# GCN residual layernorm: finer first-strip loads, double-buffered symmetric sum, PE warm-up and re-spaced transposes

A Trainium2 kernel in raw Bass, reviewed for correctness before it was run.

## The reference

~~~python
import numpy as np
import jax
import jax.numpy as jnp
def _softmax(x, axis=-1):
    return jax.nn.softmax(x, axis=axis)
def _gelu(x):
    return jax.nn.gelu(x, approximate=True)
def _silu(x):
    return jax.nn.silu(x)
def _sigmoid(x):
    return jax.nn.sigmoid(x)
def _layernorm(x, axis=-1, eps=1e-05):
    m = jnp.mean(x, axis=axis, keepdims=True)
    v = jnp.var(x, axis=axis, keepdims=True)
    return (x - m) / jnp.sqrt(v + eps)
def _scatter_add(tgt, idx, src, axis=0):
    return tgt.at[idx].add(src)
def _segment_sum(src, seg, n):
    return jax.ops.segment_sum(src, seg, n)
kernel_name = 'mk_adj_resnorm_d1_adj_r2_5c7c2e'
def setup_inputs(seed: int=0):
    np.random.seed(seed)
    _w = jnp.asarray
    def _rec_inputs():
        import jax
        import jax.numpy as jnp
        _gk = jax.random.key(seed)
        x = 7.22e-05 + 1 * jax.random.normal(jax.random.fold_in(_gk, 1), (1354, 512), jnp.float32)
        _a = jax.random.bernoulli(jax.random.fold_in(_gk, 2), 0.0014771, (1354, 1354))
        _a = jnp.logical_or(_a, jnp.swapaxes(_a, -1, -2))
        _a = jnp.logical_or(_a, jnp.eye(1354, dtype=bool))
        _af = _a.astype(jnp.float32)
        _d = jnp.maximum(_af.sum(-1), 1.0) ** (-0.5)
        _af = _af * _d[..., :, None] * _d[..., None, :]
        adj = _af
        return (x, adj)
    x, adj = _rec_inputs()
    def _L0_gnn_setup():
        import jax, jax.numpy as jnp
        import numpy as np
        N = 4096
        D = 512
        def adjacent_mat(adj):
            adj = adj + jnp.eye(adj.shape[0], dtype=adj.dtype)
            deg = jnp.sum(adj, axis=1)
            dinv = jnp.where(deg > 0, deg ** (-0.5), 0.0).astype(adj.dtype)
            return dinv[:, None] * adj * dinv[None, :]
        key = jax.random.key(seed)
        k1, k2 = jax.random.split(key)
        x = jax.random.normal(k1, (N, D), dtype=jnp.float32)
        Coefficient2 = 1e-08 * jnp.ones((N, N), dtype=jnp.float32)
        A = jax.random.uniform(k2, (N, N), dtype=jnp.float32)
        return {'x': x, 'Coefficient2': Coefficient2, 'A': A}
    _L0_gnn_all = _L0_gnn_setup()
    _L0_gnn_in = {k: v for k, v in _L0_gnn_all.items() if k in ()}
    del _L0_gnn_all
    return {'x': x, 'adj': adj}
def reference(x, adj):
    import jax
    import jax.numpy as jnp
    def _L0_gnn_ref(x, Coefficient2, A):
        import jax, jax.numpy as jnp
        import numpy as np
        N = 4096
        D = 512
        def adjacent_mat(adj):
            adj = adj + jnp.eye(adj.shape[0], dtype=adj.dtype)
            deg = jnp.sum(adj, axis=1)
            dinv = jnp.where(deg > 0, deg ** (-0.5), 0.0).astype(adj.dtype)
            return dinv[:, None] * adj * dinv[None, :]
        A_c = jax.lax.stop_gradient(A)
        adj = adjacent_mat((A_c + A_c.T) * 0.5)
        y = Coefficient2 @ adj
        y = y @ x
        return y
    x = _layernorm(x + _L0_gnn_ref(x, adj, adj), axis=-1)
    return x
_drawn_inputs = setup_inputs
def setup_inputs(seed=0):
    import zlib
    import numpy as np
    out = dict(_drawn_inputs(seed))
    spreads = {}
    factors = {}
    for name, (base, spread) in spreads.items():
        noise = np.random.default_rng([zlib.crc32(name.encode()), seed]).standard_normal(out[name].shape)
        drawn = base * np.exp(spread * noise) if base else spread * noise
        out[name] = jnp.asarray(drawn.astype(out[name].dtype))
    for name, factor in factors.items():
        out[name] = (out[name] * factor).astype(out[name].dtype)
    return out
~~~

## The kernel before

This version passed the check below.

~~~python
import concourse.bass as bass
from concourse import mybir
from contextlib import ExitStack
def gcn_residual_layernorm_kernel(nc: bass.Bass, x: bass.AP, adj: bass.AP, out: bass.AP):
    fp32 = mybir.dt.float32
    f32r = mybir.dt.float32r
    ALU = mybir.AluOpType
    ACT = mybir.ActivationFunctionType
    P = 128
    N, D = x.shape
    NT = (N + P - 1) // P
    TAIL = N - (NT - 1) * P
    FULL = NT - 1
    G1 = 6
    G2 = NT - G1
    SW = G1 * P
    NBANK = 8
    TRB = (6, 7)
    NSPLIT = 4
    NX = 4
    EPS = 1e-5
    TINY = 1.17549435e-38
    TR = 4
    def rows(t):
        return TAIL if t == NT - 1 else P
    def bank2(m):
        return (6, 7, 0, 1, 2)[m - G1]
    def bank3(i):
        return (3 + i) % NBANK
    chunks = []
    chunks_after = []
    rowchunks_after = []
    for k in range(NT):
        for i in range(k, NT, TR):
            chunks.append(("row", k, i, min(i + TR, NT)))
        rowchunks_after.append(len(chunks))
        for i in range(k + 1, NT, TR):
            chunks.append(("col", k, i, min(i + TR, NT)))
        chunks_after.append(len(chunks))
    def step_chunks(k):
        return range(chunks_after[k - 1] if k else 0, chunks_after[k])
    N1, N2 = NT, 2 * NT
    NN = N2 + 2 * NT
    def split_half(n):
        i, h = divmod(n - N2, 2)
        return i, (0, G1) if h == 0 else (G1, NT)
    ctx = ExitStack()
    with ctx:
        def sb(name, shape, dt=fp32):
            return ctx.enter_context(nc.sbuf_tensor(name, shape, dt))
        def sem(name):
            return ctx.enter_context(nc.semaphore(name))
        A = sb("A", [P, NT, N])
        AT = sb("AT", [P, NT, N])
        w_hi = sb("w_hi", [P, NSPLIT, SW], f32r)
        w_lo = sb("w_lo", [P, NSPLIT, SW], f32r)
        v_hi = sb("v_hi", [P, NT, D], f32r)
        v_lo = sb("v_lo", [P, NT, D], f32r)
        xs = sb("xs", [P, NX, D])
        ident = sb("ident", [P, P])
        ident2 = sb("ident2", [P, P])
        deg2 = sb("deg2", [P, NT])
        degc = sb("degc", [P, NT])
        power = sb("power", [P, NT])
        dinv = sb("dinv", [P, NT])
        dinvh = sb("dinvh", [P, NT])
        mhalf = sb("mhalf", [P, 1])
        stats = sb("stats", [P, NT, 6])
        mv = sb("mv", [P, NT, 2])
        veps = sb("veps", [P, NT])
        rstd = sb("rstd", [P, NT])
        bank = [ctx.enter_context(nc.psum_tensor(f"bank{b}", [P, 512], fp32)) for b in range(NBANK)]
        strip_here = [sem(f"strip_here{k}") for k in range(NT)]
        tail_here = sem("tail_here")
        x_here = [sem(f"x_here{s}") for s in range(NX)]
        consts = sem("consts")
        fills = sem("fills")
        tr_done = sem("tr_done")
        tr_out = sem("tr_out")
        diag_done = sem("diag_done")
        s_done = sem("s_done")
        degc_done = sem("degc_done")
        pow_done = sem("pow_done")
        dinv_done = sem("dinv_done")
        hi_done = sem("hi_done")
        lo_done = sem("lo_done")
        z_hi = sem("z_hi")
        z_lo = sem("z_lo")
        mm_done = sem("mm_done")
        acc_done = sem("acc_done")
        dinvh_done = sem("dinvh_done")
        u_raw = sem("u_raw")
        u_hi = sem("u_hi")
        u_lo = sem("u_lo")
        res_done = sem("res_done")
        st_done = sem("st_done")
        ag_done = sem("ag_done")
        ve_done = sem("ve_done")
        rs_done = sem("rs_done")
        ln_done = sem("ln_done")
        out_done = [sem(f"out_done{s}") for s in range(NX)]
        block = ctx.enter_context(nc.Block())
        def wait_acc(eng, m):
            if m == G1 - 1:
                eng.wait_ge(mm_done, N1)
            elif m == NT - 1:
                eng.wait_ge(mm_done, N2)
            else:
                eng.wait_ge(acc_done, m + 1 if m < G1 else m)
        @block.sync
        def _(sp):
            def load_x(n):
                t = n % NT
                if n >= NX:
                    if n - NX < NT:
                        sp.wait_ge(z_hi, n - NX + 1)
                        sp.wait_ge(z_lo, n - NX + 1)
                    else:
                        j = n - NX - NT
                        sp.wait_ge(out_done[(n - NX) % NX], 16 * ((j // NX) + 1))
                sp.dma_start(xs[:rows(t), n % NX, :], x[t * P:t * P + rows(t), :]).then_inc(x_here[n % NX], 16)
            for k in range(NT):
                r, c = k * P, (k + 1) * P
                if k < FULL:
                    sp.dma_start(A[:, k, r:N], adj[r:c, r:N]).then_inc(strip_here[k], 16)
                if k + 1 < FULL:
                    sp.dma_start(A[:, k + 1:FULL, r:c],
                                 adj[c:FULL * P, r:c].rearrange("(t p) c -> p t c", p=P)).then_inc(strip_here[k], 16)
                if k == 0:
                    sp.dma_start(A[0:64, FULL, :], adj[FULL * P:FULL * P + 64, :]).then_inc(tail_here, 16)
                    sp.dma_start(A[64:TAIL, FULL, :], adj[FULL * P + 64:N, :]).then_inc(tail_here, 16)
                load_x(k)
            for n in range(NT, NT + NX):
                load_x(n)
            for i in range(NT):
                s = (NT + i) % NX
                sp.wait_ge(ln_done, i + 1)
                sp.dma_start(out[i * P:i * P + rows(i), :], xs[:rows(i), s, :]).then_inc(out_done[s], 16)
                if i + NX < NT:
                    load_x(NT + i + NX)
            for s in range(NX):
                sp.wait_ge(out_done[s], 16 * sum((NT + i) % NX == s for i in range(NT)))
        @block.gpsimd
        def _(pool):
            nc.gpsimd.memset(ident[:], 0.0).then_inc(fills, 1)
            nc.gpsimd.memset(ident2[:], 0.0).then_inc(fills, 1)
            pool.wait_ge(fills, 2)
            nc.gpsimd.affine_select(out=ident[:], in_=ident[:], compare_op=ALU.not_equal, fill=1.0, base=0,
                                    pattern=[[-1, P]], channel_multiplier=1).then_inc(consts, 1)
            nc.gpsimd.affine_select(out=ident2[:], in_=ident2[:], compare_op=ALU.not_equal, fill=2.0, base=0,
                                    pattern=[[-1, P]], channel_multiplier=1).then_inc(consts, 1)
            nc.gpsimd.memset(mhalf[:], -0.5).then_inc(consts, 1)
            pool.wait_ge(consts, 3)
            nc.gpsimd.memset(AT[64:P, FULL, :], 0.0).then_inc(consts, 1)
            pool.wait_ge(consts, 4)
            for k in range(NT):
                p, r = rows(k), k * P
                pool.wait_ge(tr_done, (chunks_after[k - 1] if k else 0) + 1)
                nc.gpsimd.tensor_tensor(A[:p, k, r:r + p], A[:p, k, r:r + p], ident2[:p, :p],
                                        ALU.add).then_inc(diag_done, 1)
                pool.wait_ge(degc_done, k + 1)
                nc.gpsimd.tensor_tensor(power[:p, k:k + 1], degc[:p, k:k + 1], mhalf[:p, :],
                                        ALU.pow).then_inc(pow_done, 1)
            for i in range(NT):
                p = rows(i)
                pool.wait_ge(ve_done, i + 1)
                nc.gpsimd.tensor_tensor(rstd[:p, i:i + 1], veps[:p, i:i + 1], mhalf[:p, :],
                                        ALU.pow).then_inc(rs_done, 1)
        def split_source(n):
            if n < N1:
                return A[:rows(n), n, 0:SW], rows(n), SW
            if n < N2:
                k = n - N1
                return A[:rows(k), k, SW:N], rows(k), N - SW
            i, (k0, k1) = split_half(n)
            return AT[:, k0:k1, i * P:i * P + rows(i)], P, (k1 - k0) * rows(i)
        def slot(w, n):
            src, p, width = split_source(n)
            dst = w[:p, n % NSPLIT, 0:width]
            if n >= N2:
                dst = dst.rearrange("p (k c) -> p k c", c=rows(split_half(n)[0]))
            return dst
        @block.scalar
        def _(act):
            def hi(n):
                if n < N1:
                    act.wait_ge(s_done, n + 1)
                if n >= NSPLIT:
                    act.wait_ge(mm_done, n - NSPLIT + 1)
                nc.scalar.activation(slot(w_hi, n), split_source(n)[0], ACT.Copy).then_inc(hi_done, 1)
            def u_high(m):
                act.wait_ge(mm_done, N1 + m + 1)
                if m < G1:
                    act.wait_ge(u_raw, m + 1)
                    nc.scalar.activation(v_hi[:, m, :], A[:, m, 0:D], ACT.Copy).then_inc(u_hi, 1)
                else:
                    p = rows(m)
                    wait_acc(act, m)
                    nc.scalar.activation(v_hi[:p, m, :], bank[bank2(m)][:p, :], ACT.Copy,
                                         scale=dinvh[:p, m:m + 1]).then_inc(u_hi, 1)
            act.wait_ge(consts, 4)
            for k in range(NT):
                for c in step_chunks(k):
                    kind, _, i0, i1 = chunks[c]
                    act.wait_ge(tr_done, c + 1)
                    src = bank[TRB[c % 2]]
                    if kind == "row":
                        w = min(i1 * P, N) - i0 * P
                        nc.scalar.activation(AT[:rows(k), k, i0 * P:i0 * P + w], src[:rows(k), 0:w],
                                             ACT.Copy).then_inc(tr_out, 1)
                        continue
                    r = rows(k)
                    full = min(i1, FULL)
                    if full > i0:
                        ins = nc.scalar.activation(AT[:, i0:full, k * P:(k + 1) * P],
                                                   src[:, 0:(full - i0) * P].rearrange("p (t c) -> p t c", c=P),
                                                   ACT.Copy)
                    if i1 == NT:
                        ins = nc.scalar.activation(AT[:TAIL, FULL, k * P:(k + 1) * P],
                                                   src[:TAIL, (FULL - i0) * P:(NT - i0) * P], ACT.Copy)
                    ins.then_inc(tr_out, 1)
                hi(k)
                p = rows(k)
                act.wait_ge(dinv_done, k + 1)
                act.wait_ge(x_here[k % NX], 16 * (k // NX + 1))
                nc.scalar.activation(v_hi[:p, k, :], xs[:p, k % NX, :], ACT.Copy,
                                     scale=dinv[:p, k:k + 1]).then_inc(z_hi, 1)
            for n in range(N1, N1 + 3):
                hi(n)
            act.wait_ge(dinvh_done, NT)
            for m in range(G1):
                wait_acc(act, m)
                nc.scalar.activation(A[:, m, 0:D], bank[m][:, :], ACT.Copy,
                                     scale=dinvh[:, m:m + 1]).then_inc(u_raw, 1)
            hi(N1 + 3)
            for n in range(N1 + 4, N2 + 3):
                hi(n)
                if n - N1 - 4 < G1:
                    u_high(n - N1 - 4)
            for m in range(G1, NT):
                u_high(m)
            for n in range(N2 + 3, NN):
                hi(n)
        @block.vector
        def _(dve):
            def lo(n):
                dve.wait_ge(hi_done, n + 1)
                if n >= NSPLIT:
                    dve.wait_ge(mm_done, n - NSPLIT + 1)
                nc.vector.tensor_tensor(slot(w_lo, n), split_source(n)[0], slot(w_hi, n).bitcast(fp32),
                                        ALU.subtract).then_inc(lo_done, 1)
            def u_low(m):
                p = rows(m)
                dve.wait_ge(u_hi, m + 1)
                if m < G1:
                    nc.vector.tensor_tensor(v_lo[:, m, :], A[:, m, 0:D], v_hi[:, m, :].bitcast(fp32),
                                            ALU.subtract).then_inc(u_lo, 1)
                else:
                    nc.vector.scalar_tensor_tensor(v_lo[:p, m, :], bank[bank2(m)][:p, :], dinvh[:p, m:m + 1],
                                                   v_hi[:p, m, :].bitcast(fp32), ALU.mult,
                                                   ALU.subtract).then_inc(u_lo, 1)
            def finish(i):
                p, s = rows(i), (NT + i) % NX
                dve.wait_ge(mm_done, N2 + 2 * i + 2)
                dve.wait_ge(x_here[s], 16 * ((NT + i) // NX + 1))
                nc.vector.tensor_tensor(xs[:p, s, :], bank[bank3(i)][:p, :], xs[:p, s, :],
                                        ALU.add).then_inc(res_done, 1)
                dve.wait_ge(res_done, i + 1)
                nc.vector.bn_stats(stats[:p, i, :], xs[:p, s, :]).then_inc(st_done, 1)
                dve.wait_ge(st_done, i + 1)
                nc.vector.bn_aggr(mv[:p, i, :], stats[:p, i, :]).then_inc(ag_done, 1)
                dve.wait_ge(ag_done, i + 1)
                nc.vector.tensor_scalar(veps[:p, i:i + 1], mv[:p, i, 1:2], EPS, None, ALU.add).then_inc(ve_done, 1)
                dve.wait_ge(rs_done, i + 1)
                nc.vector.tensor_scalar(xs[:p, s, :], xs[:p, s, :], mv[:p, i, 0:1], rstd[:p, i:i + 1],
                                        ALU.subtract, ALU.mult).then_inc(ln_done, 1)
            for k in range(NT):
                p = rows(k)
                dve.wait_ge(tr_out, rowchunks_after[k])
                dve.wait_ge(diag_done, k + 1)
                dve.wait_ge(tr_done, chunks_after[k])
                nc.vector.scalar_tensor_tensor(A[:p, k, :], A[:p, k, :], 1.0, AT[:p, k, :], ALU.mult, ALU.add,
                                               accum_out=deg2[:p, k:k + 1]).then_inc(s_done, 1)
                dve.wait_ge(s_done, k + 1)
                nc.vector.tensor_scalar(degc[:p, k:k + 1], deg2[:p, k:k + 1], 0.5, TINY, ALU.mult,
                                        ALU.max).then_inc(degc_done, 1)
                lo(k)
                dve.wait_ge(pow_done, k + 1)
                nc.vector.scalar_tensor_tensor(dinv[:p, k:k + 1], deg2[:p, k:k + 1], 0.0, power[:p, k:k + 1],
                                               ALU.is_gt, ALU.mult).then_inc(dinv_done, 1)
                dve.wait_ge(z_hi, k + 1)
                nc.vector.scalar_tensor_tensor(v_lo[:p, k, :], xs[:p, k % NX, :], dinv[:p, k:k + 1],
                                               v_hi[:p, k, :].bitcast(fp32), ALU.mult, ALU.subtract).then_inc(z_lo, 1)
                nc.vector.tensor_scalar(dinvh[:p, k:k + 1], dinv[:p, k:k + 1], 0.5, None,
                                        ALU.mult).then_inc(dinvh_done, 1)
            dve.wait_ge(dinvh_done, NT)
            for n in range(N1, N1 + 4):
                lo(n)
            for n in range(N1 + 4, N2 + 3):
                lo(n)
                if n - N1 - 4 < G1:
                    u_low(n - N1 - 4)
            for m in range(G1, NT):
                u_low(m)
            done = 0
            for n in range(N2 + 3, NN):
                lo(n)
                if (n - N2) % 2 == 0:
                    finish(done)
                    done += 1
            while done < NT:
                finish(done)
                done += 1
        @block.tensor
        def _(pe):
            def transposes(c):
                kind, k, i0, i1 = chunks[c]
                if c >= 2:
                    pe.wait_ge(tr_out, c - 1)
                dst = bank[TRB[c % 2]]
                for i in range(i0, i1):
                    at = (i - i0) * P
                    if kind == "row":
                        src, p, w = A[:rows(i), i, k * P:k * P + rows(k)], rows(k), rows(i)
                    else:
                        src, p, w = A[:rows(k), k, i * P:i * P + rows(i)], rows(i), rows(k)
                    last = nc.tensor.transpose(dst[:p, at:at + w], src, ident[:w, :w])
                last.then_inc(tr_done, 1)
            def product(n, dst, col, k, first, last):
                p, m = rows(k), dst.shape[0]
                hi = w_hi[:p, n % NSPLIT, col:col + m]
                lo = w_lo[:p, n % NSPLIT, col:col + m]
                nc.tensor.matmul(dst, lo, v_hi[:p, k, :], start=first, stop=False)
                nc.tensor.matmul(dst, hi, v_lo[:p, k, :], start=False, stop=False)
                return nc.tensor.matmul(dst, hi, v_hi[:p, k, :], start=False, stop=last)
            def step_transposes(k):
                if k < FULL:
                    pe.wait_ge(strip_here[k], 32 if k + 1 < FULL else 16)
                return list(step_chunks(k))
            pe.wait_ge(consts, 1)
            for k in range(2):
                todo = step_transposes(k)
                if k == 0:
                    pe.wait_ge(tail_here, 32)
                for c in todo:
                    transposes(c)
            for k in range(NT):
                todo = step_transposes(k + 2) if k + 2 < NT else []
                pe.wait_ge(hi_done, k + 1)
                pe.wait_ge(lo_done, k + 1)
                pe.wait_ge(z_hi, k + 1)
                pe.wait_ge(z_lo, k + 1)
                for m in range(G1):
                    if todo:
                        transposes(todo.pop(0))
                    ins = product(k, bank[m][:, :], m * P, k, k == 0, k == NT - 1)
                    if k == NT - 1 and m < G1 - 1:
                        ins.then_inc(acc_done, 1)
                ins.then_inc(mm_done, 1)
            for k in range(NT):
                n = N1 + k
                pe.wait_ge(hi_done, n + 1)
                pe.wait_ge(lo_done, n + 1)
                for m in range(G1, NT):
                    if k == 0:
                        if bank2(m) in TRB:
                            pe.wait_ge(tr_out, len(chunks))
                        else:
                            pe.wait_ge(u_raw, bank2(m) + 1)
                    ins = product(n, bank[bank2(m)][:rows(m), :], (m - G1) * P, k, k == 0, k == NT - 1)
                    if k == NT - 1 and m < NT - 1:
                        ins.then_inc(acc_done, 1)
                ins.then_inc(mm_done, 1)
            for n in range(N2, NN):
                i, (k0, k1) = split_half(n)
                pe.wait_ge(hi_done, n + 1)
                pe.wait_ge(lo_done, n + 1)
                if k0 == 0:
                    if bank3(i) in (3, 4, 5) and i < NBANK:
                        pe.wait_ge(u_raw, bank3(i) + 1)
                    elif i < NBANK:
                        pe.wait_ge(u_lo, NT)
                    else:
                        pe.wait_ge(res_done, i - NBANK + 1)
                for k in range(k0, k1):
                    if i == 0:
                        pe.wait_ge(u_lo, k + 1)
                    ins = product(n, bank[bank3(i)][:rows(i), :], (k - k0) * rows(i), k, k == 0, k == NT - 1)
                ins.then_inc(mm_done, 1)
_INS = ["x", "adj"]
def kernel(**inputs):
    import numpy as _np
    import concourse.bacc as _bacc
    from concourse import mybir as _mybir
    from concourse.bass_utils import run_bass_kernel_spmd as _run
    nc = _bacc.Bacc("TRN2", target_bir_lowering=False, num_devices=1)
    arrays, args = {}, []
    for name in _INS:
        a = _np.ascontiguousarray(inputs[name])
        arrays[f"in_{name}"] = a
        args.append(nc.dram_tensor(f"in_{name}", a.shape, _mybir.dt.from_np(a.dtype), kind="ExternalInput").ap())
    shape = inputs["x"].shape
    args.append(nc.dram_tensor("out", shape, _mybir.dt.from_np(_np.dtype("float32")), kind="ExternalOutput").ap())
    gcn_residual_layernorm_kernel(nc, *args)
    r = _run(nc, [arrays], core_ids=[0])
    return r.results[0]["out"]
~~~

## The change

The change shortens the start of the kernel and spreads the transposes over the first product pass. Strip 0 arrives in smaller DMAs with their own semaphores, and twelve warm-up matmuls keep TensorE busy while they land. The sum A + Aᵀ goes in two halves into a ping-pong buffer `S`, so the high split can begin after the first half, and GpSimd copies the second half back into `A` for the second pass. All transposes after step 0 form one queue, and one chunk is issued before each product group from slot `TR_SLOT` onward.

~~~diff
--- before.py
+++ after.py
@@ -18,8 +18,10 @@
     TRB = (6, 7)
     NSPLIT = 4
     NX = 4
     EPS = 1e-5
+    WARM = 12
+    TR_SLOT = 2
     TINY = 1.17549435e-38
     TR = 4
     def rows(t):
         return TAIL if t == NT - 1 else P
@@ -30,10 +32,11 @@
     chunks = []
     chunks_after = []
     rowchunks_after = []
     for k in range(NT):
-        for i in range(k, NT, TR):
-            chunks.append(("row", k, i, min(i + TR, NT)))
+        cuts = sorted({*range(k, NT, TR)} if k else {*range(0, G1, TR), *range(G1, NT, TR)}) + [NT]
+        for i0, i1 in zip(cuts, cuts[1:]):
+            chunks.append(("row", k, i0, i1))
         rowchunks_after.append(len(chunks))
         for i in range(k + 1, NT, TR):
             chunks.append(("col", k, i, min(i + TR, NT)))
         chunks_after.append(len(chunks))
@@ -50,16 +53,18 @@
             return ctx.enter_context(nc.sbuf_tensor(name, shape, dt))
         def sem(name):
             return ctx.enter_context(nc.semaphore(name))
         A = sb("A", [P, NT, N])
+        S = sb("S", [P, 2, N])
         AT = sb("AT", [P, NT, N])
         w_hi = sb("w_hi", [P, NSPLIT, SW], f32r)
         w_lo = sb("w_lo", [P, NSPLIT, SW], f32r)
         v_hi = sb("v_hi", [P, NT, D], f32r)
         v_lo = sb("v_lo", [P, NT, D], f32r)
         xs = sb("xs", [P, NX, D])
         ident = sb("ident", [P, P])
         ident2 = sb("ident2", [P, P])
+        sums = sb("sums", [P, NT, 2])
         deg2 = sb("deg2", [P, NT])
         degc = sb("degc", [P, NT])
         power = sb("power", [P, NT])
         dinv = sb("dinv", [P, NT])
@@ -70,9 +75,13 @@
         veps = sb("veps", [P, NT])
         rstd = sb("rstd", [P, NT])
         bank = [ctx.enter_context(nc.psum_tensor(f"bank{b}", [P, 512], fp32)) for b in range(NBANK)]
         strip_here = [sem(f"strip_here{k}") for k in range(NT)]
+        first_here = [sem(f"first_here{j}") for j in range(4)]
         tail_here = sem("tail_here")
+        warm_done = sem("warm_done")
+        kept = sem("kept")
+        deg_done = sem("deg_done")
         x_here = [sem(f"x_here{s}") for s in range(NX)]
         consts = sem("consts")
         fills = sem("fills")
         tr_done = sem("tr_done")
@@ -118,18 +127,28 @@
                     else:
                         j = n - NX - NT
                         sp.wait_ge(out_done[(n - NX) % NX], 16 * ((j // NX) + 1))
                 sp.dma_start(xs[:rows(t), n % NX, :], x[t * P:t * P + rows(t), :]).then_inc(x_here[n % NX], 16)
-            for k in range(NT):
+            def blocks(t0, t1):
+                return A[:, t0:t1, 0:P], adj[t0 * P:t1 * P, 0:P].rearrange("(t p) c -> p t c", p=P)
+            sp.dma_start(*blocks(0, TR)).then_inc(first_here[0], 16)
+            sp.dma_start(*blocks(TR, G1)).then_inc(first_here[1], 16)
+            sp.dma_start(A[:, 0, P:SW], adj[0:P, P:SW]).then_inc(first_here[1], 16)
+            sp.dma_start(*blocks(G1, FULL)).then_inc(first_here[2], 16)
+            sp.dma_start(A[0:64, FULL, 0:P], adj[FULL * P:FULL * P + 64, 0:P]).then_inc(first_here[3], 16)
+            sp.dma_start(A[64:TAIL, FULL, 0:P], adj[FULL * P + 64:N, 0:P]).then_inc(first_here[3], 16)
+            sp.dma_start(A[:, 0, SW:N], adj[0:P, SW:N]).then_inc(first_here[3], 16)
+            load_x(0)
+            for k in range(1, NT):
                 r, c = k * P, (k + 1) * P
+                if k == 1:
+                    sp.dma_start(A[0:64, FULL, P:N], adj[FULL * P:FULL * P + 64, P:N]).then_inc(tail_here, 16)
+                    sp.dma_start(A[64:TAIL, FULL, P:N], adj[FULL * P + 64:N, P:N]).then_inc(tail_here, 16)
                 if k < FULL:
                     sp.dma_start(A[:, k, r:N], adj[r:c, r:N]).then_inc(strip_here[k], 16)
                 if k + 1 < FULL:
                     sp.dma_start(A[:, k + 1:FULL, r:c],
                                  adj[c:FULL * P, r:c].rearrange("(t p) c -> p t c", p=P)).then_inc(strip_here[k], 16)
-                if k == 0:
-                    sp.dma_start(A[0:64, FULL, :], adj[FULL * P:FULL * P + 64, :]).then_inc(tail_here, 16)
-                    sp.dma_start(A[64:TAIL, FULL, :], adj[FULL * P + 64:N, :]).then_inc(tail_here, 16)
                 load_x(k)
             for n in range(NT, NT + NX):
                 load_x(n)
             for i in range(NT):
@@ -160,16 +179,19 @@
                                         ALU.add).then_inc(diag_done, 1)
                 pool.wait_ge(degc_done, k + 1)
                 nc.gpsimd.tensor_tensor(power[:p, k:k + 1], degc[:p, k:k + 1], mhalf[:p, :],
                                         ALU.pow).then_inc(pow_done, 1)
+                pool.wait_ge(s_done, 2 * k + 2)
+                pool.wait_ge(tr_done, chunks_after[k])
+                nc.gpsimd.tensor_copy(A[:p, k, SW:N], S[:p, k % 2, SW:N]).then_inc(kept, 1)
             for i in range(NT):
                 p = rows(i)
                 pool.wait_ge(ve_done, i + 1)
                 nc.gpsimd.tensor_tensor(rstd[:p, i:i + 1], veps[:p, i:i + 1], mhalf[:p, :],
                                         ALU.pow).then_inc(rs_done, 1)
         def split_source(n):
             if n < N1:
-                return A[:rows(n), n, 0:SW], rows(n), SW
+                return S[:rows(n), n % 2, 0:SW], rows(n), SW
             if n < N2:
                 k = n - N1
                 return A[:rows(k), k, SW:N], rows(k), N - SW
             i, (k0, k1) = split_half(n)
@@ -183,9 +205,11 @@
         @block.scalar
         def _(act):
             def hi(n):
                 if n < N1:
-                    act.wait_ge(s_done, n + 1)
+                    act.wait_ge(s_done, 2 * n + 1)
+                elif n < N2:
+                    act.wait_ge(kept, n - N1 + 1)
                 if n >= NSPLIT:
                     act.wait_ge(mm_done, n - NSPLIT + 1)
                 nc.scalar.activation(slot(w_hi, n), split_source(n)[0], ACT.Copy).then_inc(hi_done, 1)
             def u_high(m):
@@ -197,30 +221,37 @@
                     p = rows(m)
                     wait_acc(act, m)
                     nc.scalar.activation(v_hi[:p, m, :], bank[bank2(m)][:p, :], ACT.Copy,
                                          scale=dinvh[:p, m:m + 1]).then_inc(u_hi, 1)
+            def evacuate(c):
+                kind, k, i0, i1 = chunks[c]
+                act.wait_ge(tr_done, c + 1)
+                src = bank[TRB[c % 2]]
+                if kind == "row":
+                    w = min(i1 * P, N) - i0 * P
+                    nc.scalar.activation(AT[:rows(k), k, i0 * P:i0 * P + w], src[:rows(k), 0:w],
+                                         ACT.Copy).then_inc(tr_out, 1)
+                    return
+                full = min(i1, FULL)
+                if full > i0:
+                    ins = nc.scalar.activation(AT[:, i0:full, k * P:(k + 1) * P],
+                                               src[:, 0:(full - i0) * P].rearrange("p (t c) -> p t c", c=P),
+                                               ACT.Copy)
+                if i1 == NT:
+                    ins = nc.scalar.activation(AT[:TAIL, FULL, k * P:(k + 1) * P],
+                                               src[:TAIL, (FULL - i0) * P:(NT - i0) * P], ACT.Copy)
+                ins.then_inc(tr_out, 1)
             act.wait_ge(consts, 4)
+            nc.scalar.activation(AT[:, 0, 0:1], ident[:, 0:1], ACT.Copy).then_inc(warm_done, 1)
+            act.wait_ge(warm_done, 1)
             for k in range(NT):
-                for c in step_chunks(k):
-                    kind, _, i0, i1 = chunks[c]
-                    act.wait_ge(tr_done, c + 1)
-                    src = bank[TRB[c % 2]]
-                    if kind == "row":
-                        w = min(i1 * P, N) - i0 * P
-                        nc.scalar.activation(AT[:rows(k), k, i0 * P:i0 * P + w], src[:rows(k), 0:w],
-                                             ACT.Copy).then_inc(tr_out, 1)
-                        continue
-                    r = rows(k)
-                    full = min(i1, FULL)
-                    if full > i0:
-                        ins = nc.scalar.activation(AT[:, i0:full, k * P:(k + 1) * P],
-                                                   src[:, 0:(full - i0) * P].rearrange("p (t c) -> p t c", c=P),
-                                                   ACT.Copy)
-                    if i1 == NT:
-                        ins = nc.scalar.activation(AT[:TAIL, FULL, k * P:(k + 1) * P],
-                                                   src[:TAIL, (FULL - i0) * P:(NT - i0) * P], ACT.Copy)
-                    ins.then_inc(tr_out, 1)
+                todo = list(step_chunks(k))
+                early = rowchunks_after[k] - (chunks_after[k - 1] if k else 0) + 1
+                for c in todo[:early]:
+                    evacuate(c)
                 hi(k)
+                for c in todo[early:]:
+                    evacuate(c)
                 p = rows(k)
                 act.wait_ge(dinv_done, k + 1)
                 act.wait_ge(x_here[k % NX], 16 * (k // NX + 1))
                 nc.scalar.activation(v_hi[:p, k, :], xs[:p, k % NX, :], ACT.Copy,
@@ -275,14 +306,25 @@
                 nc.vector.tensor_scalar(xs[:p, s, :], xs[:p, s, :], mv[:p, i, 0:1], rstd[:p, i:i + 1],
                                         ALU.subtract, ALU.mult).then_inc(ln_done, 1)
             for k in range(NT):
                 p = rows(k)
-                dve.wait_ge(tr_out, rowchunks_after[k])
-                dve.wait_ge(diag_done, k + 1)
-                dve.wait_ge(tr_done, chunks_after[k])
-                nc.vector.scalar_tensor_tensor(A[:p, k, :], A[:p, k, :], 1.0, AT[:p, k, :], ALU.mult, ALU.add,
-                                               accum_out=deg2[:p, k:k + 1]).then_inc(s_done, 1)
-                dve.wait_ge(s_done, k + 1)
+                if k >= 2:
+                    dve.wait_ge(kept, k - 1)
+                for h, (c0, c1) in enumerate(((0, SW), (SW, N))):
+                    if k == 0:
+                        dve.wait_ge(tr_out, 2 if h == 0 else rowchunks_after[0])
+                    else:
+                        dve.wait_ge(tr_out, rowchunks_after[k])
+                    dve.wait_ge(diag_done, k + 1)
+                    if k == 0:
+                        dve.wait_ge(first_here[1 + 2 * h], 32 + 16 * h)
+                    nc.vector.scalar_tensor_tensor(S[:p, k % 2, c0:c1], A[:p, k, c0:c1], 1.0, AT[:p, k, c0:c1],
+                                                   ALU.mult, ALU.add,
+                                                   accum_out=sums[:p, k, h:h + 1]).then_inc(s_done, 1)
+                dve.wait_ge(s_done, 2 * k + 2)
+                nc.vector.tensor_tensor(deg2[:p, k:k + 1], sums[:p, k, 0:1], sums[:p, k, 1:2],
+                                        ALU.add).then_inc(deg_done, 1)
+                dve.wait_ge(deg_done, k + 1)
                 nc.vector.tensor_scalar(degc[:p, k:k + 1], deg2[:p, k:k + 1], 0.5, TINY, ALU.mult,
                                         ALU.max).then_inc(degc_done, 1)
                 lo(k)
                 dve.wait_ge(pow_done, k + 1)
@@ -332,28 +374,38 @@
                 lo = w_lo[:p, n % NSPLIT, col:col + m]
                 nc.tensor.matmul(dst, lo, v_hi[:p, k, :], start=first, stop=False)
                 nc.tensor.matmul(dst, hi, v_lo[:p, k, :], start=False, stop=False)
                 return nc.tensor.matmul(dst, hi, v_hi[:p, k, :], start=False, stop=last)
-            def step_transposes(k):
-                if k < FULL:
-                    pe.wait_ge(strip_here[k], 32 if k + 1 < FULL else 16)
-                return list(step_chunks(k))
+            def next_transposes():
+                c = pending.pop(0)
+                k = chunks[c][1]
+                if c == chunks_after[k - 1]:
+                    pe.wait_ge(strip_here[k], 32 if k + 1 < FULL else 16) if k < FULL else None
+                    if k == 1:
+                        pe.wait_ge(tail_here, 32)
+                transposes(c)
             pe.wait_ge(consts, 1)
-            for k in range(2):
-                todo = step_transposes(k)
-                if k == 0:
-                    pe.wait_ge(tail_here, 32)
-                for c in todo:
-                    transposes(c)
+            for _ in range(WARM):
+                nc.tensor.matmul(bank[0][:, 0:P], ident[:, :], ident[:, :], start=True, stop=True)
+            for c in step_chunks(0):
+                if c == 0:
+                    pe.wait_ge(first_here[0], 16)
+                elif c == 1:
+                    pe.wait_ge(first_here[1], 32)
+                elif c == 2:
+                    pe.wait_ge(first_here[2], 16)
+                elif c == 3:
+                    pe.wait_ge(first_here[3], 48)
+                transposes(c)
+            pending = list(range(chunks_after[0], len(chunks)))
             for k in range(NT):
-                todo = step_transposes(k + 2) if k + 2 < NT else []
                 pe.wait_ge(hi_done, k + 1)
                 pe.wait_ge(lo_done, k + 1)
                 pe.wait_ge(z_hi, k + 1)
                 pe.wait_ge(z_lo, k + 1)
                 for m in range(G1):
-                    if todo:
-                        transposes(todo.pop(0))
+                    if pending and k * G1 + m >= TR_SLOT:
+                        next_transposes()
                     ins = product(k, bank[m][:, :], m * P, k, k == 0, k == NT - 1)
                     if k == NT - 1 and m < G1 - 1:
                         ins.then_inc(acc_done, 1)
                 ins.then_inc(mm_done, 1)
~~~

## The check

The check is the build for the chip, then a run in the instruction-level simulator with its race detector on. The run must end, and the outputs must be finite and agree with the reference within bounds. The ways it can end:

A. it passes
B. a data race: two accesses to the same memory (SBUF, PSUM or DRAM) that nothing orders, a PSUM bank conflict among them
C. a semaphore race: a wait that different increments can meet, or an increment or clear that is not ordered with a wait and can change what the wait sees
D. deadlock or hang: instructions wait on each other for ever, whether the build finds the cycle, the simulator stops, or the run times out
E. NaN or inf turns up in an output or on the way
F. wrong values: finite, but they differ from the reference by more than the check allows
G. a read of memory that was never written or still holds another tile's data, or an access out of bounds
H. the build refuses the kernel: no space, an operand or instruction that the hardware rules do not allow, or a check of the builder such as low-precision accumulation
I. the chip stops the program with an error

## The review, before the run

Sizes: N = 1354, NT = 11, FULL = 10, TAIL = 74, G1 = 6, SW = 768.

**Chunk table.** Step 0 has row cuts [0, 4, 6, 10, 11], so 4 row chunks and 3 col chunks. That gives `rowchunks_after[0]` = 4 and `chunks_after[0]` = 7. Step 1 has row chunks 7, 8, 9 and col chunks 10, 11, 12, so `rowchunks_after[1]` = 10 and `chunks_after[1]` = 13. There are 40 chunks in all.

**TensorE against ScalarE: the least trusted place.**
- All seven chunks of step 0 are issued before any product. After that, chunks leave only through `if pending and k * G1 + m >= TR_SLOT: next_transposes()`, one per slot.
- With `TR_SLOT = 2`, product 0 uses slots 2 to 5 and issues chunks 7, 8, 9 and 10. Chunk 11 belongs to slot 6, which is k = 1, m = 0.
- That slot lies behind `pe.wait_ge(z_hi, k + 1)` with k = 1, so TensorE needs `z_hi` to reach 2.
- ScalarE at k = 1 has `early` = 10 − 7 + 1 = 4. It evacuates chunks 7 to 10, runs `hi(1)`, then runs `for c in todo[early:]: evacuate(c)` for chunks 11 and 12.
- `evacuate(11)` starts with `act.wait_ge(tr_done, c + 1)`, which is `tr_done` ≥ 12. Only chunks 0 to 10 have been issued, so `tr_done` stands at 11.
- The activation that raises `z_hi` to 2 comes after those evacuations in ScalarE program order.

TensorE therefore waits for `z_hi` = 2 before issuing chunk 11, and ScalarE waits for chunk 11 before raising `z_hi`. No other instruction increments either semaphore.

The other engines also stop. VectorE waits at `dve.wait_ge(z_hi, k + 1)`. GpSimd waits at `pool.wait_ge(tr_done, chunks_after[k])`, that is 13. Sync waits in `load_x(5)` for `z_hi` ≥ 2. The old code issued steps 0 and 1 before product 0 and step k + 2 during product k, so it had no such cycle. Six slots in product 0 would have held chunks 7 to 12 exactly; starting at slot 2 leaves two of them behind.

**What runs before that point, checked for an earlier failure.**
- First loads: the waits of 16, 32, 16 and 48 on `first_here` equal the full counts of 1, 2, 1 and 3 DMAs. Chunks 0 to 6 read only blocks already covered. `tail_here` at 32 and `strip_here[1]` at 32 guard chunk 7.
- Coverage of `A`: column block 0 of every strip comes from the new block loads, and the rest from the strip and tail loads. No gap.
- First half of the sum: `tr_out` ≥ 2 covers `AT[:, 0, 0:768]`, and `first_here[1]` ≥ 32 plus `diag_done` covers `A[:, 0, 0:768]`. The second half waits for `tr_out` 4 and `first_here[3]` 48.
- Diagonal add: it waits for the first row chunk of its step, the only transpose that reads that block.
- Copy-back to `A[:p, k, SW:N]`: it waits for `s_done` 2k + 2 and for all transposes of step k, so both kinds of reader are finished.
- `S` reuse at k = 2: `kept` ≥ 1 covers the copy. The `lo(0)` read is earlier VectorE work, covered by VectorE's own wait for `s_done` ≥ 4 at k = 1, and the `hi(0)` read is covered through `hi_done`.
- Banks 6 and 7: chunk c waits for `tr_out` ≥ c − 1, and ScalarE still evacuates in chunk order.
- Warm-up: the matmuls write bank 0 on the same engine before product 0, which starts with `start=True`. The write to `AT[:, 0, 0:1]` is followed by a wait on `warm_done`.
- Space: the buffers total about 210,000 bytes per partition. The Trainium skill's SBUF page gives about 208 KiB usable, so they fit narrowly. 52 semaphores are within the 256 on the core, of which some are reserved.
- Numerics: the degree is now the sum of two partial sums, a rounding change only.

Chances: A 3%, B 2%, C 1%, D 90%, E 0.5%, F 1%, G 1%, H 1%, I 0.5%.

Forecast: D

## The result

The version deadlocked.

~~~text
DeadlockException: Deadlock detected!
simulate(): machine quiescent with 12 timeline(s) still parked — deadlock:
  core 0 I-1087: parked on SemWait { wait: SyncWait { sync_type: semaphore, id: 134, ant_name: Some("z_hi"), wait_mode: sem_ge_imm, wait_value: Some(2), wait_reg: None }, receive_overhead_ns: 12 }
  core 0 I-183: parked on SemWait { wait: SyncWait { sync_type: semaphore, id: 125, ant_name: Some("tr_done"), wait_mode: sem_ge_imm, wait_value: Some(13), wait_reg: None }, receive_overhead_ns: 35 }
  core 0 I-185: parked on DeviceAcquire { device: Engine { engine: Pool, component: WAIT_STAGE }, role: OTHER, parts: DeviceParts { mask: 65535, mode: 0 } }
  core 0 I-187: parked on DeviceAcquire { device: Engine { engine: Pool, component: WAIT_STAGE }, role: OTHER, parts: DeviceParts { mask: 65535, mode: 0 } }
  core 0 I-189: parked on DeviceAcquire { device: Engine { engine: Pool, component: WAIT_STAGE }, role: OTHER, parts: DeviceParts { mask: 65535, mode: 0 } }
  core 0 I-305: parked on SemWait { wait: SyncWait { sync_type: semaphore, id: 125, ant_name: Some("tr_done"), wait_mode: sem_ge_imm, wait_value: Some(12), wait_reg: None }, receive_overhead_ns: 8 }
  core 0 I-307: parked on DeviceAcquire { device: Engine { engine: Activation, component: WAIT_STAGE }, role: OTHER, parts: DeviceParts { mask: 65535, mode: 0 } }
  core 0 I-309: parked on DeviceAcquire { device: Engine { engine: Activation, component: WAIT_STAGE }, role: OTHER, parts: DeviceParts { mask: 65535, mode: 0 } }
  core 0 I-582: parked on SemWait { wait: SyncWait { sync_type: semaphore, id: 134, ant_name: Some("z_hi"), wait_mode: sem_ge_imm, wait_value: Some(2), wait_reg: None }, receive_overhead_ns: 7 }
  core 0 I-583: parked on DeviceAcquire { device: Engine { engine: DVE, component: WAIT_STAGE }, role: OTHER, parts: DeviceParts { mask: 65535, mode: 0 } }
  core 0 I-586: parked on DeviceAcquire { device: Engine { engine: DVE, component: WAIT_STAGE }, role: OTHER, parts: DeviceParts { mask: 65535, mode: 0 } }
  core 0 I-79: parked on SemWait { wait: SyncWait { sync_type: semaphore, id: 134, ant_name: Some("z_hi"), wait_mode: sem_ge_imm, wait_value: Some(2), wait_reg: None }, receive_overhead_ns: 0 }
  Core 0: ACT waits for PE, PE waits for ACT.
  Core 0: ACT is stuck at I-305 (Activation, kernel.py:236): tr_done (Sem125) is 11 and must be >= 12. PE I-1091 (Matmult, kernel.py:369) would add 1, but comes 4 instructions after I-1087, where PE is stuck; 28 more instructions would add to it.
[cut]
~~~

## The repair

A later version passed the same check. Against the failing version:

~~~diff
--- before.py
+++ after.py
@@ -398,6 +398,8 @@
                 transposes(c)
             pending = list(range(chunks_after[0], len(chunks)))
             for k in range(NT):
+                while pending and chunks[pending[0]][1] <= k:
+                    next_transposes()
                 pe.wait_ge(hi_done, k + 1)
                 pe.wait_ge(lo_done, k + 1)
                 pe.wait_ge(z_hi, k + 1)
~~~

## Why

**The fault.** The transposes after step 0 moved into one queue:

`pending = list(range(chunks_after[0], len(chunks)))`

They leave it only inside the product loop:

`if pending and k * G1 + m >= TR_SLOT:`

The replaced code issued steps 0 and 1 in `for k in range(2):`, before any product, and step k + 2 during product k. Nothing in the new code ensures that all of step k is issued before TensorE waits for results that need it.

**Counts.** Step 0 holds chunks 0 to 6, and step 1 holds chunks 7 to 12. Product 0 has six slots. With `TR_SLOT = 2` the slots m = 2 to 5 issue chunks 7, 8, 9 and 10. Chunks 11 and 12 stay in `pending`.

**TensorE order.** After product 0, the trip k = 1 starts with `pe.wait_ge(hi_done, k + 1)`, the `lo_done` wait, `pe.wait_ge(z_hi, k + 1)` and the `z_lo` wait. Chunk 11 comes after these, in slot m = 0.

**ScalarE order.** In the trip k = 1, `early` is 10 − 7 + 1 = 4. ScalarE evacuates chunks 7 to 10, runs `hi(1)`, and then runs `evacuate(11)`, which opens with `act.wait_ge(tr_done, c + 1)`, that is 12. The activation that raises `z_hi` to 2 stands behind `evacuate(11)` and `evacuate(12)`.

So TensorE, the holder of chunk 11, stands before it waiting for `z_hi` = 2. ScalarE, the holder of that increment, stands before it waiting for chunk 11.

**The message agrees.** I-1087 is parked on `z_hi` ≥ 2. ScalarE is at I-305, where "tr_done (Sem125) is 11 and must be >= 12", which is chunks 0 to 10 done. The "28 more instructions" are chunks 12 to 39.

The rest are victims:
- I-183 waits for `tr_done` ≥ 13, which is GpSimd's `pool.wait_ge(tr_done, chunks_after[k])` at k = 1.
- I-582 is VectorE's `dve.wait_ge(z_hi, k + 1)` at k = 1.
- I-79 is Sync in `load_x(5)`.

**The repair.** Two lines go in ahead of the four waits:

`while pending and chunks[pending[0]][1] <= k:`
`    next_transposes()`

At k = 0 the head of the queue is chunk 7, of step 1, so nothing is drained. At k = 1 chunks 11 and 12 are issued before the `z_hi` wait. They need `tr_out` ≥ 10 and ≥ 11, which ScalarE's evacuation of chunks 7 to 10 supplies ahead of `hi(1)`. ScalarE can then reach `tr_done` 12 and 13 and raise `z_hi`.

Product 1 then issues 13 to 18, which covers step 2 (13 to 17). By count, the drain has nothing to do at later trips. Without it, the unchanged spacing would also have fallen one chunk short at k = 2: product 1 would have issued 11 to 16, leaving chunk 17 behind the k = 2 waits.

This is a cure. It moves the needed increments ahead of the wait in TensorE's program and weakens no wait. The repair has no other lines.

**What played no part.** The warm-up matmuls, the split first loads, the `S` halves and the copy back into `A` are unchanged in the version that passed.

**Alternative.** `TR_SLOT = 0` alone would issue chunks 7 to 12 in product 0 and 13 to 18 in product 1, which fits by count (not run). It would leave the rule implicit.

**Not settled.** The runs do not show whether the new order is faster than the original.

## On a chip

It would hang on a chip too (not run): both waits are in the program, and the only increments that could meet them lie behind them on the other engine. This rests on the code and on the Trainium skill's page on debugging hangs, which names an unsatisfiable set of semaphore waits as a cause of kernel hangs.

## The review in hindsight

The review was right, and named the two waits that the tool later reported. The deciding step was counting slots against chunks: "With `TR_SLOT = 2`, product 0 uses slots 2 to 5 and issues chunks 7, 8, 9 and 10." It then placed chunk 11 behind TensorE's k = 1 wait and placed `z_hi` = 2 behind `evacuate(11)` on ScalarE. Its predicted value of `tr_done`, 11, and the stalls of VectorE, GpSimd and Sync all match the message.

One sentence is loose: "No other instruction increments either semaphore." The tool counts 28 further instructions that would add to `tr_done`. What matters is that they stand behind the same parked TensorE wait. The review also did not carry the count to k = 2, where the same spacing would have come up one chunk short.

## What to carry to other kernels

When work is moved out of a prologue into slots of a later loop, count how many items each trip issues and compare with what the next trip's opening waits need. For each such wait, find the instruction that raises the semaphore on the other engine, list what that engine waits for before it, and check that every item named there is issued ahead of the first wait. A drain at the top of the trip that issues everything belonging to this step states the rule in code and does not depend on the spacing constant.
